# Softmax denominators moved from the first score pass to the second, with PSUM banks and the step lag re-divided

A Trainium2 kernel in Tile, reviewed for correctness before it was run.

## The reference

~~~python
import numpy as np
import jax
import jax.numpy as jnp
def _softmax(x, axis=-1):
    return jax.nn.softmax(x, axis=axis)
def _gelu(x):
    return jax.nn.gelu(x, approximate=True)
def _silu(x):
    return jax.nn.silu(x)
def _sigmoid(x):
    return jax.nn.sigmoid(x)
def _layernorm(x, axis=-1, eps=1e-05):
    m = jnp.mean(x, axis=axis, keepdims=True)
    v = jnp.var(x, axis=axis, keepdims=True)
    return (x - m) / jnp.sqrt(v + eps)
def _scatter_add(tgt, idx, src, axis=0):
    return tgt.at[idx].add(src)
def _segment_sum(src, seg, n):
    return jax.ops.segment_sum(src, seg, n)
kernel_name = 'mk_prb_d1_jaxref_r4_046dae'
def setup_inputs(seed: int=0):
    np.random.seed(seed)
    _w = jnp.asarray
    def _L0_attn_setup():
        import jax, jax.numpy as jnp
        import numpy as np
        D_MODEL = 1024
        N_HEADS = 32
        HEAD_DIM = D_MODEL // N_HEADS
        CLIP_QKV = 8.0
        ALIBI_BIAS_MAX = 8.0
        LN_EPS = 1e-05
        def _alibi_slopes(n_heads: int, bias_max: float) -> jnp.ndarray:
            next_pow2 = 2 ** int(np.ceil(np.log2(n_heads)))
            m = np.arange(1, next_pow2 + 1, dtype=np.float32) * (bias_max / next_pow2)
            slopes = 1.0 / np.power(2.0, m)
            if next_pow2 != n_heads:
                slopes = np.concatenate([slopes[1::2], slopes[::2]])[:n_heads]
            return jnp.asarray(slopes)
        def _layer_norm(x, w, b):
            mu = jnp.mean(x, axis=-1, keepdims=True)
            var = jnp.mean(jnp.square(x - mu), axis=-1, keepdims=True)
            return (x - mu) * jax.lax.rsqrt(var + LN_EPS) * w + b
        key = jax.random.key(seed)
        ks = jax.random.split(key, 3)
        B, S = (1, 512)
        hidden_states = jax.random.normal(ks[0], (B, S, D_MODEL), dtype=jnp.float32)
        Wqkv = jax.random.normal(ks[1], (3 * D_MODEL, D_MODEL), dtype=jnp.float32) * 0.02
        Wout = jax.random.normal(ks[2], (D_MODEL, D_MODEL), dtype=jnp.float32) * 0.02
        return {'hidden_states': hidden_states, 'Wqkv': Wqkv, 'q_ln_w': jnp.ones((D_MODEL,), jnp.float32), 'q_ln_b': jnp.zeros((D_MODEL,), jnp.float32), 'k_ln_w': jnp.ones((D_MODEL,), jnp.float32), 'k_ln_b': jnp.zeros((D_MODEL,), jnp.float32), 'Wout': Wout}
    _L0_attn_in = _L0_attn_setup()
    def _L0_ffn_setup():
        import jax, jax.numpy as jnp
        import numpy as np
        def binarize_weight(W):
            alpha = jnp.mean(jnp.abs(W), axis=tuple(range(1, W.ndim)), keepdims=True)
            return alpha * jnp.sign(W)
        key = jax.random.key(seed)
        k1, k2, k3 = jax.random.split(key, 3)
        B, S, D_IN, D_OUT = (4, 512, 1024, 1024)
        x = jax.random.normal(k1, (B, S, D_IN), dtype=jnp.float32)
        weight_real = jax.random.normal(k2, (D_OUT, D_IN), dtype=jnp.float32)
        bias = jax.random.normal(k3, (D_OUT,), dtype=jnp.float32)
        return {'x': x, 'weight_real': weight_real, 'bias': bias}
    _L0_ffn_in = _L0_ffn_setup()
    _d = {'L0_attn_hidden_states': _L0_attn_in['hidden_states'], 'L0_attn_Wqkv': _L0_attn_in['Wqkv'], 'L0_attn_q_ln_w': _L0_attn_in['q_ln_w'], 'L0_attn_q_ln_b': _L0_attn_in['q_ln_b'], 'L0_attn_k_ln_w': _L0_attn_in['k_ln_w'], 'L0_attn_k_ln_b': _L0_attn_in['k_ln_b'], 'L0_attn_Wout': _L0_attn_in['Wout'], 'L0_ffn_weight_real': _L0_ffn_in['weight_real'], 'L0_ffn_bias': _L0_ffn_in['bias']}
    _x0 = _d['L0_attn_hidden_states']
    _d['L0_attn_hidden_states'] = jax.random.normal(jax.random.fold_in(jax.random.key(seed), 1), (2, 1024, 1024), dtype=_x0.dtype)
    del _x0
    return _d
def reference(L0_attn_hidden_states, L0_attn_Wqkv, L0_attn_q_ln_w, L0_attn_q_ln_b, L0_attn_k_ln_w, L0_attn_k_ln_b, L0_attn_Wout, L0_ffn_weight_real, L0_ffn_bias):
    def _L0_attn_ref(hidden_states, Wqkv, q_ln_w, q_ln_b, k_ln_w, k_ln_b, Wout):
        import jax, jax.numpy as jnp
        import numpy as np
        D_MODEL = 1024
        N_HEADS = 32
        HEAD_DIM = D_MODEL // N_HEADS
        CLIP_QKV = 8.0
        ALIBI_BIAS_MAX = 8.0
        LN_EPS = 1e-05
        def _alibi_slopes(n_heads: int, bias_max: float) -> jnp.ndarray:
            next_pow2 = 2 ** int(np.ceil(np.log2(n_heads)))
            m = np.arange(1, next_pow2 + 1, dtype=np.float32) * (bias_max / next_pow2)
            slopes = 1.0 / np.power(2.0, m)
            if next_pow2 != n_heads:
                slopes = np.concatenate([slopes[1::2], slopes[::2]])[:n_heads]
            return jnp.asarray(slopes)
        def _layer_norm(x, w, b):
            mu = jnp.mean(x, axis=-1, keepdims=True)
            var = jnp.mean(jnp.square(x - mu), axis=-1, keepdims=True)
            return (x - mu) * jax.lax.rsqrt(var + LN_EPS) * w + b
        B, S, _ = hidden_states.shape
        qkv = jnp.einsum('bsd,ed->bse', hidden_states, Wqkv)
        qkv = jnp.clip(qkv, -CLIP_QKV, CLIP_QKV)
        q, k, v = jnp.split(qkv, [D_MODEL, 2 * D_MODEL], axis=-1)
        q = _layer_norm(q, q_ln_w, q_ln_b)
        k = _layer_norm(k, k_ln_w, k_ln_b)
        q = q.reshape(B, S, N_HEADS, HEAD_DIM)
        k = k.reshape(B, S, N_HEADS, HEAD_DIM)
        v = v.reshape(B, S, N_HEADS, HEAD_DIM)
        scale = HEAD_DIM ** (-0.5)
        scores = jnp.einsum('bqhd,bkhd->bhqk', q, k) * scale
        slopes = _alibi_slopes(N_HEADS, ALIBI_BIAS_MAX)
        pos = jnp.arange(S)
        rel = (pos[None, :] - pos[:, None]).astype(jnp.float32)
        scores = scores + slopes[None, :, None, None] * rel[None, None]
        causal = pos[None, :] <= pos[:, None]
        scores = jnp.where(causal[None, None], scores, jnp.float32(-1e+30))
        probs = jax.nn.softmax(scores, axis=-1)
        out = jnp.einsum('bhqk,bkhd->bqhd', probs, v).reshape(B, S, D_MODEL)
        return jnp.einsum('bsd,ed->bse', out, Wout)
    def _L0_ffn_ref(x, weight_real, bias):
        import jax, jax.numpy as jnp
        import numpy as np
        def binarize_weight(W):
            alpha = jnp.mean(jnp.abs(W), axis=tuple(range(1, W.ndim)), keepdims=True)
            return alpha * jnp.sign(W)
        W = binarize_weight(weight_real)
        return jnp.einsum('bsi,oi->bso', x, W) + bias
    x = L0_attn_hidden_states
    xn = _layernorm(x, axis=-1)
    x = x + _L0_attn_ref(xn, L0_attn_Wqkv, L0_attn_q_ln_w, L0_attn_q_ln_b, L0_attn_k_ln_w, L0_attn_k_ln_b, L0_attn_Wout) + _L0_ffn_ref(xn, L0_ffn_weight_real, L0_ffn_bias)
    return x
_drawn_inputs = setup_inputs
def setup_inputs(seed=0):
    import zlib
    import numpy as np
    out = dict(_drawn_inputs(seed))
    spreads = {'L0_attn_q_ln_w': (1.0, 0.6),
     'L0_attn_q_ln_b': (0.0, 0.8),
     'L0_attn_k_ln_w': (1.0, 0.6),
     'L0_attn_k_ln_b': (0.0, 0.8)}
    factors = {'L0_attn_Wqkv': 8.0, 'L0_attn_Wout': 8.0}
    for name, (base, spread) in spreads.items():
        noise = np.random.default_rng([zlib.crc32(name.encode()), seed]).standard_normal(out[name].shape)
        drawn = base * np.exp(spread * noise) if base else spread * noise
        out[name] = jnp.asarray(drawn.astype(out[name].dtype))
    for name, factor in factors.items():
        out[name] = (out[name] * factor).astype(out[name].dtype)
    return out
~~~

## The kernel before

This version passed the check below.

~~~python
from contextlib import ExitStack
import concourse.bass as bass
import concourse.tile as tile
from concourse import mybir
from concourse.masks import make_identity
from concourse._compat import with_exitstack
FP = mybir.dt.float32
FR = mybir.dt.float32r
BF = mybir.dt.bfloat16
AF = mybir.ActivationFunctionType
ALU = mybir.AluOpType
AX = mybir.AxisListType
N_HEADS = 32
HEAD_DIM = 32
CLIP_QKV = 8.0
ALIBI_BIAS_MAX = 8.0
EPS = 1e-5
MASKED = -3.0e38
LOWEST = -3.4e38
@with_exitstack
def parallel_block_kernel(
    ctx: ExitStack,
    tc: tile.TileContext,
    x: bass.AP,
    wqkv_t: bass.AP,
    q_w: bass.AP,
    q_b: bass.AP,
    k_w: bass.AP,
    k_b: bass.AP,
    wout_t: bass.AP,
    wffn_t: bass.AP,
    bias: bass.AP,
    out: bass.AP,
):
    nc = tc.nc
    B, S, D = x.shape
    P = 128
    NT = S // P
    NC = D // P
    HALF = 512
    NH2 = D // HALF
    G = 4
    NQB = S // HALF
    NQ = HALF // P
    LAG = 11
    RING = 18
    AHEAD, BEHIND = 40, 12
    PAIR, SHORT, TURN = 1.83, 2.06, 0.55
    PART, FOLD, SWITCH = 0.95 / 512, 0.3 / 512, 0.1
    QK_SCALE = HEAD_DIM ** (-0.5)
    slopes = [2.0 ** (-(h + 1) * ALIBI_BIAS_MAX / N_HEADS) for h in range(N_HEADS)]
    ctx.enter_context(tc.manual_schedule())
    const = ctx.enter_context(tc.tile_pool(name="const", bufs=1))
    big = ctx.enter_context(tc.tile_pool(name="big", bufs=1))
    wpool = ctx.enter_context(tc.tile_pool(name="w", bufs=RING))
    group = ctx.enter_context(tc.tile_pool(name="group", bufs=3))
    work = ctx.enter_context(tc.tile_pool(name="work", bufs=2))
    small = ctx.enter_context(tc.tile_pool(name="small", bufs=4))
    dram = ctx.enter_context(tc.tile_pool(name="dram", bufs=2, space=bass.MemoryType.DRAM))
    ps_s = ctx.enter_context(tc.tile_pool(name="ps_s", bufs=5, space=bass.MemoryType.PSUM))
    ps_f = ctx.enter_context(tc.tile_pool(name="ps_f", bufs=2, space=bass.MemoryType.PSUM))
    ps_o = ctx.enter_context(tc.tile_pool(name="ps_o", bufs=1, space=bass.MemoryType.PSUM))
    nc.scalar.preload_act_table_set("natural_log_exp_and_others")
    ident = const.tile([P, P], FP, tag="ident", name="ident")
    make_identity(nc, ident)
    ident_b = const.tile([P, P], BF, tag="ident_b", name="ident_b")
    nc.vector.tensor_copy(ident_b, ident)
    ones_b = const.tile([P, P], BF, tag="ones_b", name="ones_b")
    nc.vector.memset(ones_b, 1.0)
    mean_w = const.tile([P, P], FP, tag="mean_w", name="mean_w")
    nc.vector.memset(mean_w, 1.0 / D)
    eps_t = const.tile([P, 1], FP, tag="eps", name="eps_t")
    nc.vector.memset(eps_t, EPS)
    NO = NT
    rel = const.tile([P, S], FP, tag="rel", name="rel")
    behind = const.tile([P, P], FP, tag="behind", name="behind")
    pos = const.tile([P, G, NQ], FP, tag="pos", name="pos")
    off = const.tile([P, NO], FP, tag="off", name="off")
    kpos = const.tile([P, N_HEADS, NO], FP, tag="kpos", name="kpos")
    steep = const.tile([P, N_HEADS, 1], FP, tag="steep", name="steep")
    inv_q = const.tile([P, NC], FP, tag="inv_q", name="inv_q")
    lnp = const.tile([P, 4, NC], FP, tag="lnp", name="lnp")
    lnq = const.tile([P, 2, NC], FP, tag="lnq", name="lnq")
    alpha = const.tile([P, D], FP, tag="alpha", name="alpha")
    shift_b = const.tile([P, NQ, P], BF, tag="shift", name="shift_b")
    bias_bc = const.tile([P, D], FP, tag="bias_bc", name="bias_bc")
    def constants():
        for j, src in enumerate((q_w, q_b, k_w, k_b)):
            nc.sync.dma_start(lnp[:, j, :], src)
        yield 0.0
        nc.gpsimd.iota(
            rel,
            pattern=[[1, S]],
            base=-(S - P),
            channel_multiplier=-1,
            allow_small_or_imprecise_dtypes=True,
        )
        nc.gpsimd.affine_select(
            out=rel,
            in_=rel,
            compare_op=ALU.is_ge,
            fill=MASKED,
            base=S - P,
            pattern=[[-1, S]],
            channel_multiplier=1,
        )
        nc.gpsimd.memset(behind, 0.0)
        nc.gpsimd.affine_select(
            out=behind,
            in_=behind,
            compare_op=ALU.is_ge,
            fill=MASKED,
            base=0,
            pattern=[[1, P]],
            channel_multiplier=-1,
        )
        nc.gpsimd.iota(
            pos,
            pattern=[[0, G], [P, NQ]],
            base=-(HALF // 2),
            channel_multiplier=1,
            allow_small_or_imprecise_dtypes=True,
        )
        nc.gpsimd.iota(
            off,
            pattern=[[P, NO]],
            base=-(NT - NT // NQB) * P - HALF // 2,
            channel_multiplier=1,
            allow_small_or_imprecise_dtypes=True,
        )
        for h in range(N_HEADS):
            if h % 2 == 0:
                yield 0.0
            nc.gpsimd.tensor_scalar(kpos[:, h, :], off, slopes[h], None, ALU.mult)
            nc.vector.memset(steep[:, h, :], 1.0 / slopes[h])
            r0 = HEAD_DIM * (h % G)
            nc.vector.memset(
                inv_q[r0 : r0 + HEAD_DIM, h // G : h // G + 1], QK_SCALE / slopes[h]
            )
        for j in range(2):
            nc.vector.tensor_tensor(lnq[:, j, :], lnp[:, j, :], inv_q, ALU.mult)
        nc.gpsimd.memset(shift_b, 0.0)
        nc.gpsimd.dma_start(bias_bc, bias.partition_broadcast(P))
    stream = []
    for b in range(B):
        for what, e0 in (("k", D), ("q", 0), ("v", 2 * D)):
            stream.append((f"{what}{b}", wqkv_t, e0))
    stream.append(("f", wffn_t, 0))
    stream.append(("o", wout_t, 0))
    W = {}
    to_load = [
        (what, src, e0, n, c)
        for what, src, e0 in stream
        for n in range(NH2)
        for c in range(NC)
    ]
    def load_weights(count):
        for _ in range(min(count, len(to_load))):
            what, src, e0, n, c = to_load.pop(0)
            w = wpool.tile([P, HALF], FP, tag="w", name=f"w_{what}_{n}_{c}")
            nc.sync.dma_start(
                w, src[c * P : (c + 1) * P, e0 + n * HALF : e0 + (n + 1) * HALF]
            )
            W[what, n, c] = w
    done = set()
    sides = []
    def advance_sides():
        time = 0.0
        for s in list(sides):
            cost = next(s, None)
            if cost is None:
                sides.remove(s)
            else:
                time += cost
        return time
    def io_tile(name):
        return work.tile([P, D], FP, tag="io", name=name, bufs=5)
    def raw_tile(name):
        return work.tile([P, D], FP, tag="raw", name=name, bufs=3)
    def fill_tile(name):
        return ps_f.tile([P, HALF], FP, tag="f", name=name)
    def tokens(t):
        return slice(t * P, (t + 1) * P)
    def half(n):
        return slice(n * HALF, (n + 1) * HALF)
    kd, qd, vd, od, xd, part = ({} for _ in range(6))
    for b in range(B):
        for what, d in (("k", kd), ("q", qd), ("o", od), ("x", xd)):
            d[b] = dram.tile([NC, P, S], FP, tag=f"{what}d", name=f"{what}d_{b}")
        vd[b] = dram.tile([S, D], FP, tag="vd", name=f"vd_{b}")
        part[b] = dram.tile([S, D], FP, tag="part", name=f"part_{b}")
    def products(ps, lhs, what, n, last):
        for c in range(NC):
            nc.tensor.matmul(
                ps, lhs[:, c, :], W[what, n, c], start=(c == 0), stop=(c == NC - 1)
            )
            if last:
                load_weights(1)
            if c % 2 == 1 and c < NC - 1:
                yield PAIR
    def stats_of(src, what):
        stats = small.tile([P, NH2, 6], FP, tag="stats", name=f"stats_{what}")
        for n in range(NH2):
            nc.vector.bn_stats(stats[:, n, :], src[:, half(n)])
        return stats
    def spread(stats, what):
        mv = small.tile([P, 2], FP, tag="mv", name=f"mv_{what}")
        nc.vector.bn_aggr(mv, stats.rearrange("p n s -> p (n s)"))
        rstd = small.tile([P, 1], FP, tag="rstd", name=f"rstd_{what}")
        nc.scalar.activation(rstd, mv[:, 1:2], AF.Ln, bias=eps_t)
        nc.scalar.activation(rstd, rstd, AF.Exp, scale=-0.5)
        t = small.tile([P, 1], FP, tag="newton", name=f"newton_{what}")
        nc.gpsimd.tensor_tensor(t, rstd, rstd, ALU.mult)
        nc.gpsimd.tensor_scalar(mv[:, 1:2], mv[:, 1:2], EPS, -0.5, ALU.add, ALU.mult)
        nc.gpsimd.tensor_tensor(t, t, mv[:, 1:2], ALU.mult)
        nc.gpsimd.tensor_scalar(t, t, 1.5, None, ALU.add)
        nc.gpsimd.tensor_tensor(rstd, rstd, t, ALU.mult)
        return mv, rstd
    def transposed(src, c0, what):
        ps = ps_f.tile([P, 4, P], FP, tag="f", name=f"tr_{what}_{c0}")
        for j in range(4):
            nc.tensor.transpose(
                ps[:, j, :], src[:, (c0 + j) * P : (c0 + j + 1) * P], ident
            )
        return ps
    xT = {}
    xin = {}
    def load_x(b, t):
        xin[b, t] = io_tile(f"x_{b}_{t}")
        nc.sync.dma_start(xin[b, t], x[b, tokens(t), :])
    xn = {}
    def normalize_x(b, t):
        what = f"x{b}_{t}"
        src = xin.pop((b, t))
        stats = stats_of(src, what)
        mv, rstd = spread(stats, what)
        yield 0.0
        xn[b, t] = raw_tile(f"xn_{b}_{t}")
        nc.vector.tensor_scalar(
            xn[b, t], src, mv[:, 0:1], rstd, ALU.subtract, ALU.mult
        )
    def turn_x(b, t):
        if t == 0:
            xT[b] = big.tile([P, NC, S], FP, tag="big", name=f"xT_{b}")
        src = xn.pop((b, t))
        for c0 in range(0, NC, 4):
            ps = transposed(src, c0, f"x{b}_{t}")
            dst = xT[b][:, c0 : c0 + 4, tokens(t)]
            if c0 == 0:
                nc.scalar.copy(dst, ps)
            else:
                nc.vector.tensor_copy(dst, ps)
            yield TURN
        nc.gpsimd.dma_start(
            xd[b][:, :, tokens(t)].rearrange("c p s -> p c s"), xT[b][:, :, tokens(t)]
        )
    def layernorm(b, t):
        yield from normalize_x(b, t)
        yield 0.0
        yield from turn_x(b, t)
    def clip(dst, ps):
        nc.vector.tensor_scalar(dst, ps, -CLIP_QKV, CLIP_QKV, ALU.max, ALU.min)
    def to_channels(what, b, t, raw, par, at, d):
        name = f"{what}{b}_{t}"
        stats = stats_of(raw, name)
        mv, rstd = spread(stats, name)
        yield 0.0
        yield 0.0
        nc.vector.tensor_scalar(raw, raw, mv[:, 0:1], rstd, ALU.subtract, ALU.mult)
        yield 0.0
        dst = work.tile([P, NC, P], FP, tag="io", name=f"{what}T_{b}_{t}", bufs=5)
        for c0 in range(0, NC, 4):
            tr = transposed(raw, c0, name)
            for c in range(c0, c0 + 4):
                sc, bi = par[:, at, c : c + 1], par[:, at + 1, c : c + 1]
                if c0 == 0:
                    nc.scalar.activation(
                        dst[:, c, :], tr[:, c - c0, :], AF.Identity, bias=bi, scale=sc
                    )
                else:
                    nc.vector.tensor_scalar(
                        dst[:, c, :], tr[:, c - c0, :], sc, bi, ALU.mult, ALU.add
                    )
            yield TURN
        nc.gpsimd.dma_start(d[b][:, :, tokens(t)].rearrange("c p s -> p c s"), dst)
        if t == NT - 1:
            done.add((what, b))
    def keys_or_queries(what, b):
        par, at, d = (lnp, 2, kd) if what == "k" else (lnq, 0, qd)
        if what == "k":
            if b == 0:
                load_x(b, 0)
                load_weights(RING)
                load_x(b, 1)
                yield from normalize_x(b, 0)
            yield from turn_x(b, 0)
        for t in range(NT):
            if what == "k" and t + 1 < NT:
                sides.append(layernorm(b, t + 1))
                if t + 2 < NT:
                    load_x(b, t + 2)
            raw = raw_tile(f"{what}raw_{b}_{t}")
            lhs = xT[b][:, :, tokens(t)]
            for n in range(NH2):
                ps = fill_tile(f"mm_{what}{b}_{t}_{n}")
                yield from products(ps, lhs, f"{what}{b}", n, t == NT - 1)
                clip(raw[:, half(n)], ps)
                yield PAIR
            sides.append(to_channels(what, b, t, raw, par, at, d))
    def values(b):
        for t in range(NT):
            if t == NT - 1 and b + 1 < B:
                load_x(b + 1, 0)
                sides.append(normalize_x(b + 1, 0))
                load_x(b + 1, 1)
            dst = io_tile(f"v_{b}_{t}")
            for n in range(NH2):
                ps = fill_tile(f"mm_v{b}_{t}_{n}")
                yield from products(
                    ps, xT[b][:, :, tokens(t)], f"v{b}", n, t == NT - 1
                )
                clip(dst[:, half(n)], ps)
                yield PAIR
            nc.gpsimd.dma_start(vd[b][tokens(t), :], dst)
        done.add(("v", b))
    def binary_linear():
        sg = big.tile([P, NC, D], FR, tag="big", name="sg")
        order = [(n, c) for n in range(NH2) for c in range(NC)]
        size = {}
        def magnitude(a):
            n, c = order[a]
            w = W["f", n, c]
            size[a] = raw_tile(f"absw_{n}_{c}")
            nc.vector.scalar_tensor_tensor(
                size[a][:, :HALF], w, -1.0, w, ALU.mult, ALU.max
            )
            nc.scalar.activation(sg[:, c, half(n)], w, AF.Sign)
        magnitude(0)
        magnitude(1)
        for a, (n, c) in enumerate(order):
            if c == 0:
                ps = fill_tile(f"ps_a_{n}")
            if a + 2 < len(order):
                magnitude(a + 2)
            load_weights(1)
            nc.tensor.matmul(
                ps, mean_w, size.pop(a)[:, :HALF], start=(c == 0), stop=(c == NC - 1)
            )
            if c == NC - 1:
                nc.vector.tensor_copy(alpha[:, half(n)], ps)
            yield PAIR / 2
        every = [(b, t) for b in range(B) for t in range(NT)]
        ready = {}
        def prepare(b, t):
            xt = work.tile([P, NC, P], FP, tag="io", name=f"xt_{b}_{t}", bufs=5)
            nc.sync.dma_start(xt, xd[b][:, :, tokens(t)].rearrange("c p s -> p c s"))
            xr = io_tile(f"xr_{b}_{t}")
            nc.sync.dma_start(xr, x[b, tokens(t), :])
            yield 0.0
            nc.gpsimd.tensor_tensor(xr, xr, bias_bc, ALU.add)
            hl = []
            for c0 in range(0, NC, 4):
                two = work.tile(
                    [P, 2, 4, P], FR, tag="hl", name=f"hl_{b}_{t}_{c0}", bufs=3
                )
                high, low = two[:, 0, :, :], two[:, 1, :, :]
                whole = xt[:, c0 : c0 + 4, :]
                nc.vector.tensor_copy(high, whole)
                nc.vector.tensor_tensor(low, whole, high.bitcast(FP), ALU.subtract)
                hl.append(two)
                ready[b, t] = xr, hl
                yield 0.0
        for _ in prepare(*every[0]):
            pass
        for a, (b, t) in enumerate(every):
            xr, hl = ready.pop((b, t))
            if a + 1 < len(every):
                sides.append(prepare(*every[a + 1]))
            fo = raw_tile(f"fo_{b}_{t}")
            for n in range(NH2):
                ps = fill_tile(f"mm_f{b}_{t}_{n}")
                for m in range(2 * NC):
                    c = m // 2
                    nc.tensor.matmul(
                        ps,
                        hl[c // 4][:, m % 2, c % 4, :],
                        sg[:, c, half(n)],
                        start=(m == 0),
                        stop=(m == 2 * NC - 1),
                    )
                    if m == 7:
                        yield SHORT
                nc.vector.tensor_tensor(
                    fo[:, half(n)], ps, alpha[:, half(n)], ALU.mult
                )
                yield SHORT
            nc.gpsimd.tensor_tensor(xr, xr, fo, ALU.add)
            nc.gpsimd.dma_start(part[b][tokens(t), :], xr)
    def output(b, qb):
        ot, xr = {}, {}
        def load(t):
            ot[t] = work.tile([P, NC, P], FP, tag="io", name=f"ot_{b}_{t}", bufs=5)
            nc.sync.dma_start(ot[t], od[b][:, :, tokens(t)].rearrange("c p s -> p c s"))
            xr[t] = io_tile(f"po_{b}_{t}")
            nc.sync.dma_start(xr[t], part[b][tokens(t), :])
        while ("o", b, qb) not in done:
            yield None
        load(qb * NQ)
        for t in range(qb * NQ, (qb + 1) * NQ):
            if t + 1 < (qb + 1) * NQ:
                load(t + 1)
            for n in range(NH2):
                ps = fill_tile(f"mm_o{b}_{t}_{n}")
                yield from products(ps, ot[t], "o", n, False)
                dst = xr[t][:, half(n)]
                nc.vector.tensor_tensor(dst, dst, ps, ALU.add)
                yield PAIR
            nc.gpsimd.dma_start(out[b, tokens(t), :], xr[t])
    def pieces():
        for b in range(B):
            yield from keys_or_queries("k", b)
            yield from keys_or_queries("q", b)
            yield from values(b)
        yield from binary_linear()
        for b in range(B):
            for qb in range(NQB):
                yield from output(b, qb)
    left = {"pieces": pieces(), "time": 0.0}
    def fill(time):
        left["time"] += time
        while left["time"] > 0.0:
            cost = next(left["pieces"], None)
            if cost is None:
                left["time"] = 0.0
                break
            left["time"] -= cost + advance_sides()
    def fill_until(what):
        while what not in done:
            left["time"] = 0.0
            fill(0.01)
    st = {}
    def load_keys(b, qb, g):
        q = group.tile([P, HALF], FP, tag="q", name=f"qg_{b}_{qb}_{g}", bufs=5)
        nc.sync.dma_start(q, qd[b][g][:, half(qb)])
        k = []
        for n in range(qb + 1):
            k.append(group.tile([P, HALF], FP, tag="k", name=f"kg_{b}_{qb}_{g}_{n}", bufs=6))
            nc.sync.dma_start(k[n], kd[b][g][:, half(n)])
        st["q", b, qb, g], st["k", b, qb, g] = q, k
    def load_values(b, qb, g):
        v = []
        for n in range(qb + 1):
            v.append(
                group.tile([P, NQ, P], FP, tag="v", name=f"vg_{b}_{qb}_{g}_{n}", bufs=4)
            )
            nc.sync.dma_start(
                v[n],
                vd[b][half(n), g * P : (g + 1) * P].rearrange("(t p) d -> p t d", p=P),
            )
        st["v", b, qb, g] = v
    def open_block(*block):
        for what in ("mx", "nm", "den"):
            st[(what,) + block] = small.tile(
                [P, G, NQ], FP, tag=what, name=f"{what}_{block}", bufs=3
            )
    def first_scores(b, qb, g, i, k0):
        L = (i + 1) * P
        n = min(HALF, L - k0)
        q, k = st["q", b, qb, g], st["k", b, qb, g][k0 // HALF]
        at = i - qb * NQ
        for j in range(G):
            r = slice(32 * j, 32 * j + 32)
            ps = ps_s.tile([P, HALF], FP, tag="s", name=f"s1_{b}_{g}_{i}_{k0}_{j}")
            nc.tensor.matmul(
                ps[:, :n], q[r, tokens(at)], k[r, :n], start=True, stop=True
            )
            st["s1", j] = ps
        for j in range(G):
            ps = st.pop(("s1", j))
            if k0 == 0:
                st["pr", b, g, i, j] = work.tile(
                    [P, S], FP, tag="pr", name=f"pr_{b}_{g}_{i}_{j}", bufs=5
                )
            pr = st["pr", b, g, i, j]
            o0 = S - L + k0
            m = st["mx", b, qb, g][:, j, at : at + 1]
            nc.vector.tensor_tensor_reduce(
                out=pr[:, k0 : k0 + n],
                in0=ps[:, :n],
                in1=rel[:, o0 : o0 + n],
                scale=slopes[g * G + j],
                scalar=LOWEST if k0 == 0 else m,
                op0=ALU.add,
                op1=ALU.max,
                accum_out=m,
            )
        if k0 + n < L:
            return None
        nm, den = st["nm", b, qb, g], st["den", b, qb, g]
        nc.vector.tensor_scalar(
            nm[:, :, at], st["mx", b, qb, g][:, :, at], -1.0, None, ALU.mult
        )
        def sums():
            for j in range(G):
                pr = st.pop(("pr", b, g, i, j))
                nc.scalar.activation(
                    pr[:, :L],
                    pr[:, :L],
                    AF.Exp,
                    bias=nm[:, j, at : at + 1],
                    accum_out=den[:, j, at : at + 1],
                )
        return sums
    def shifts(b, qb, g):
        nm, den = st.pop(("nm", b, qb, g)), st.pop(("den", b, qb, g))
        st.pop(("mx", b, qb, g))
        nc.scalar.activation(den, den, AF.Ln)
        yield True
        sh = small.tile([P, G, NQ], FP, tag="sh", name=f"sh_{b}_{qb}_{g}", bufs=2)
        nc.vector.tensor_tensor(sh, nm, den, ALU.subtract)
        nc.vector.tensor_tensor(sh, sh, steep[:, g * G : (g + 1) * G, :].to_broadcast([P, G, NQ]), ALU.mult)
        nc.vector.tensor_tensor(sh, sh, pos, ALU.subtract)
        sb = shift_b.rearrange("p i (j r) -> p j i r", j=G)
        for n in range(3):
            nc.vector.tensor_copy(sb[:, :, :, n], sh)
            if n < 2:
                nc.vector.tensor_tensor(sh, sh, sb[:, :, :, n], ALU.subtract)
        yield True
        ps = ps_f.tile([P, NQ, P], BF, tag="f", name=f"trs_{b}_{qb}_{g}")
        for i in range(NQ):
            nc.tensor.transpose(ps[:, i, :], shift_b[:, i, :], ident_b)
        rows = small.tile([P, HALF], BF, tag="rows", name=f"rows_{b}_{qb}_{g}", bufs=4)
        nc.vector.tensor_copy(rows, ps.rearrange("p i q -> p (i q)"))
        st["rows", b, qb, g] = rows
    def second_scores(b, qb, g, kt):
        q0 = max(kt * P - qb * HALF, 0)
        n = HALF - q0
        q, rows = st["q", b, qb, g], st["rows", b, qb, g]
        k = st["k", b, qb, g][kt // NQ]
        banks = [
            ps_s.tile([P, HALF], FP, tag="s", name=f"s2_{b}_{g}_{qb}_{kt}_{j}")
            for j in range(G)
        ]
        for j in range(G):
            r = slice(32 * j, 32 * j + 32)
            nc.tensor.matmul(
                banks[j][:, :n], k[r, tokens(kt % NQ)], q[r, q0:], start=True, stop=False
            )
        for j in range(G):
            r = slice(32 * j, 32 * j + 3)
            nc.tensor.matmul(
                banks[j][:, :n], ones_b[r, :], rows[r, q0:], start=False, stop=True
            )
        a = kt - qb * NQ + NT - NQ
        for j in range(G):
            if kt >= qb * NQ:
                nc.vector.tensor_tensor(banks[j][:, :P], banks[j][:, :P], behind, ALU.add)
        for j in range(G):
            h = g * G + j
            pT = work.tile(
                [P, HALF], FP, tag="pT", name=f"pT_{b}_{g}_{qb}_{kt}_{j}", bufs=8
            )
            nc.scalar.activation(
                pT[:, :n],
                banks[j][:, :n],
                AF.Exp,
                bias=kpos[:, h, a : a + 1],
                scale=slopes[h],
            )
            st["pT", j] = pT
    def weigh_values(b, qb, g, kt):
        q0 = max(kt * P - qb * HALF, 0)
        n = HALF - q0
        last = (qb + 1) * NQ - 1
        if kt == 0:
            st["o"] = ps_o.tile([P, HALF], FP, tag="o", name=f"o_{b}_{g}_{qb}")
        po = st["o"]
        v = st["v", b, qb, g][kt // NQ]
        for j in range(G):
            nc.tensor.matmul(
                po[32 * j : 32 * j + 32, q0:],
                v[:, kt % NQ, 32 * j : 32 * j + 32],
                st.pop(("pT", j))[:, :n],
                start=(kt == 0),
                stop=(kt == last),
            )
        if kt == last:
            ot = work.tile([P, HALF], FP, tag="ot", name=f"o_{b}_{g}_{qb}")
            nc.vector.tensor_copy(ot, st.pop("o"))
            nc.gpsimd.dma_start(od[b][g][:, half(qb)], ot)
            if g == NC - 1:
                done.add(("o", b, qb))
    blocks = [(b, qb, g) for b in range(B) for qb in range(NQB) for g in range(NC)]
    first, second, opens, closes, weighs = [], [], {}, {}, {}
    for b, qb, g in blocks:
        opens[len(first)] = b, qb, g
        weighs[len(second) + LAG] = b, qb, g
        for i in range(qb * NQ, (qb + 1) * NQ):
            for k0 in range(0, (i + 1) * P, HALF):
                first.append((b, qb, g, i, k0))
        for kt in range((qb + 1) * NQ):
            second.append((b, qb, g, kt))
        closes[len(first)] = b, qb, g
    steps = len(first) + LAG + 1
    def time_of(n):
        time = 0.0
        if n < len(first):
            i, k0 = first[n][3:]
            time += min(HALF, (i + 1) * P - k0) * PART + SWITCH
        for m, part_ in ((n - LAG, PART + FOLD), (n - LAG - 1, PART)):
            if 0 <= m < len(second):
                qb, kt = second[m][1], second[m][3]
                time += (HALF - max(kt * P - qb * HALF, 0)) * part_ + SWITCH
        return time
    middle = len(first) // B + LAG
    proj = NT * NH2 * NC / 2 * PAIR
    shares = []
    for n0, n1, fills in (
        (0, middle, 3 * proj + AHEAD * PAIR + 6 * NT * TURN),
        (middle, steps, 1.5 * proj + NC * PAIR + B * NT * 4 * SHORT - BEHIND * PAIR),
    ):
        shares.append((fills + sum(time_of(n) for n in range(n0, n1))) / (n1 - n0))
    sides.append(constants())
    fill_until(("q", 0))
    load_keys(*blocks[0])
    fill(proj - AHEAD * PAIR)
    sums, chains = None, []
    for n in range(steps):
        if n + 4 in opens:
            block = opens[n + 4]
            fill_until(("q", block[0]))
            load_keys(*block)
        if n + 2 in weighs:
            block = weighs[n + 2]
            fill_until(("v", block[0]))
            load_values(*block)
        free = max(shares[n >= middle] - time_of(n), 0.0)
        if n < len(first):
            if n in opens:
                open_block(*opens[n])
            held = first_scores(*first[n])
        else:
            held = None
        if sums is not None:
            sums()
        sums = held
        for c in list(chains):
            if next(c, None) is None:
                chains.remove(c)
        if n in closes:
            chains.append(shifts(*closes[n]))
            next(chains[-1])
        fill(free / 2)
        m = n - LAG
        if 0 <= m - 1 < len(second):
            weigh_values(*second[m - 1])
        if 0 <= m < len(second):
            second_scores(*second[m])
        fill(free / 2)
    fill(float("inf"))
_OUT = ((2, 1024, 1024), "float32")
def kernel(**inputs):
    import numpy as _np
    import concourse.bacc as _bacc
    import concourse.tile as _tile
    from concourse import mybir as _mybir
    from concourse.bass_utils import run_bass_kernel_spmd as _run
    def given(name):
        return _np.asarray(inputs[name])
    def columns(name):
        return _np.ascontiguousarray(given(name).reshape(-1, 128).T)
    def transposed(name):
        return _np.ascontiguousarray(given(name).T)
    laid = {
        "x": _np.ascontiguousarray(given("L0_attn_hidden_states")),
        "wqkv_t": transposed("L0_attn_Wqkv"),
        "q_w": columns("L0_attn_q_ln_w"),
        "q_b": columns("L0_attn_q_ln_b"),
        "k_w": columns("L0_attn_k_ln_w"),
        "k_b": columns("L0_attn_k_ln_b"),
        "wout_t": transposed("L0_attn_Wout"),
        "wffn_t": transposed("L0_ffn_weight_real"),
        "bias": _np.ascontiguousarray(given("L0_ffn_bias")),
    }
    nc = _bacc.Bacc("TRN2", target_bir_lowering=False, num_devices=1)
    arrays, args = {}, []
    for name, a in laid.items():
        arrays[f"in_{name}_dram"] = a
        args.append(
            nc.dram_tensor(
                f"in_{name}_dram", a.shape, _mybir.dt.from_np(a.dtype), kind="ExternalInput"
            ).ap()
        )
    shape, dtype = _OUT
    args.append(
        nc.dram_tensor(
            "out_dram", shape, _mybir.dt.from_np(_np.dtype(dtype)), kind="ExternalOutput"
        ).ap()
    )
    with _tile.TileContext(nc) as tc:
        parallel_block_kernel(tc, *args)
    r = _run(nc, [arrays], core_ids=[0])
    return r.results[0]["out_dram"]
~~~

## The change

The first score pass now only finds each query's row maximum, in units of score divided by slope, so its exponentials, its logarithm and the `pr` buffers go away. The second pass produces unnormalised probabilities. GpSimd adds them over the key tiles into the tile of `kt == 0`, a matmul with `ones` sums that tile over partitions, and `divide` multiplies the attention output by the reciprocal. Scores get six PSUM banks and the filler work one, with the filler borrowing score banks while it runs alone; `LAG` falls from 11 to 9.

~~~diff
--- before.py
+++ after.py
@@ -41,9 +41,9 @@
     NH2 = D // HALF
     G = 4
     NQB = S // HALF
     NQ = HALF // P
-    LAG = 11
+    LAG = 9
     RING = 18
     AHEAD, BEHIND = 40, 12
     PAIR, SHORT, TURN = 1.83, 2.06, 0.55
     PART, FOLD, SWITCH = 0.95 / 512, 0.3 / 512, 0.1
@@ -56,18 +56,20 @@
     group = ctx.enter_context(tc.tile_pool(name="group", bufs=3))
     work = ctx.enter_context(tc.tile_pool(name="work", bufs=2))
     small = ctx.enter_context(tc.tile_pool(name="small", bufs=4))
     dram = ctx.enter_context(tc.tile_pool(name="dram", bufs=2, space=bass.MemoryType.DRAM))
-    ps_s = ctx.enter_context(tc.tile_pool(name="ps_s", bufs=5, space=bass.MemoryType.PSUM))
-    ps_f = ctx.enter_context(tc.tile_pool(name="ps_f", bufs=2, space=bass.MemoryType.PSUM))
+    ps_s = ctx.enter_context(tc.tile_pool(name="ps_s", bufs=6, space=bass.MemoryType.PSUM))
+    ps_f = ctx.enter_context(tc.tile_pool(name="ps_f", bufs=1, space=bass.MemoryType.PSUM))
     ps_o = ctx.enter_context(tc.tile_pool(name="ps_o", bufs=1, space=bass.MemoryType.PSUM))
     nc.scalar.preload_act_table_set("natural_log_exp_and_others")
     ident = const.tile([P, P], FP, tag="ident", name="ident")
     make_identity(nc, ident)
     ident_b = const.tile([P, P], BF, tag="ident_b", name="ident_b")
     nc.vector.tensor_copy(ident_b, ident)
     ones_b = const.tile([P, P], BF, tag="ones_b", name="ones_b")
     nc.vector.memset(ones_b, 1.0)
+    ones = const.tile([P, HEAD_DIM], FP, tag="ones", name="ones")
+    nc.vector.memset(ones, 1.0)
     mean_w = const.tile([P, P], FP, tag="mean_w", name="mean_w")
     nc.vector.memset(mean_w, 1.0 / D)
     eps_t = const.tile([P, 1], FP, tag="eps", name="eps_t")
     nc.vector.memset(eps_t, EPS)
@@ -76,9 +78,8 @@
     behind = const.tile([P, P], FP, tag="behind", name="behind")
     pos = const.tile([P, G, NQ], FP, tag="pos", name="pos")
     off = const.tile([P, NO], FP, tag="off", name="off")
     kpos = const.tile([P, N_HEADS, NO], FP, tag="kpos", name="kpos")
-    steep = const.tile([P, N_HEADS, 1], FP, tag="steep", name="steep")
     inv_q = const.tile([P, NC], FP, tag="inv_q", name="inv_q")
     lnp = const.tile([P, 4, NC], FP, tag="lnp", name="lnp")
     lnq = const.tile([P, 2, NC], FP, tag="lnq", name="lnq")
     alpha = const.tile([P, D], FP, tag="alpha", name="alpha")
@@ -131,9 +132,8 @@
         for h in range(N_HEADS):
             if h % 2 == 0:
                 yield 0.0
             nc.gpsimd.tensor_scalar(kpos[:, h, :], off, slopes[h], None, ALU.mult)
-            nc.vector.memset(steep[:, h, :], 1.0 / slopes[h])
             r0 = HEAD_DIM * (h % G)
             nc.vector.memset(
                 inv_q[r0 : r0 + HEAD_DIM, h // G : h // G + 1], QK_SCALE / slopes[h]
             )
@@ -176,9 +176,13 @@
     def io_tile(name):
         return work.tile([P, D], FP, tag="io", name=name, bufs=5)
     def raw_tile(name):
         return work.tile([P, D], FP, tag="raw", name=name, bufs=3)
+    def score_bank(name):
+        return ps_s.tile([P, HALF], FP, tag="s", name=name)
     def fill_tile(name):
+        if left["alone"]:
+            return score_bank(name)
         return ps_f.tile([P, HALF], FP, tag="f", name=name)
     def tokens(t):
         return slice(t * P, (t + 1) * P)
     def half(n):
@@ -216,9 +220,9 @@
         nc.gpsimd.tensor_scalar(t, t, 1.5, None, ALU.add)
         nc.gpsimd.tensor_tensor(rstd, rstd, t, ALU.mult)
         return mv, rstd
     def transposed(src, c0, what):
-        ps = ps_f.tile([P, 4, P], FP, tag="f", name=f"tr_{what}_{c0}")
+        ps = ps_s.tile([P, 4, P], FP, tag="s", name=f"tr_{what}_{c0}")
         for j in range(4):
             nc.tensor.transpose(
                 ps[:, j, :], src[:, (c0 + j) * P : (c0 + j + 1) * P], ident
             )
@@ -424,9 +428,9 @@
         yield from binary_linear()
         for b in range(B):
             for qb in range(NQB):
                 yield from output(b, qb)
-    left = {"pieces": pieces(), "time": 0.0}
+    left = {"pieces": pieces(), "time": 0.0, "alone": True}
     def fill(time):
         left["time"] += time
         while left["time"] > 0.0:
             cost = next(left["pieces"], None)
@@ -458,90 +462,60 @@
                 vd[b][half(n), g * P : (g + 1) * P].rearrange("(t p) d -> p t d", p=P),
             )
         st["v", b, qb, g] = v
     def open_block(*block):
-        for what in ("mx", "nm", "den"):
-            st[(what,) + block] = small.tile(
-                [P, G, NQ], FP, tag=what, name=f"{what}_{block}", bufs=3
-            )
+        st[("mx",) + block] = small.tile(
+            [P, G, NQ], FP, tag="mx", name="mx_{}_{}_{}".format(*block), bufs=3
+        )
     def first_scores(b, qb, g, i, k0):
         L = (i + 1) * P
         n = min(HALF, L - k0)
         q, k = st["q", b, qb, g], st["k", b, qb, g][k0 // HALF]
         at = i - qb * NQ
+        banks = [score_bank(f"s1_{b}_{g}_{i}_{k0}_{j}") for j in range(G)]
         for j in range(G):
             r = slice(32 * j, 32 * j + 32)
-            ps = ps_s.tile([P, HALF], FP, tag="s", name=f"s1_{b}_{g}_{i}_{k0}_{j}")
             nc.tensor.matmul(
-                ps[:, :n], q[r, tokens(at)], k[r, :n], start=True, stop=True
-            )
-            st["s1", j] = ps
-        for j in range(G):
-            ps = st.pop(("s1", j))
-            if k0 == 0:
-                st["pr", b, g, i, j] = work.tile(
-                    [P, S], FP, tag="pr", name=f"pr_{b}_{g}_{i}_{j}", bufs=5
-                )
-            pr = st["pr", b, g, i, j]
+                banks[j][:, :n], q[r, tokens(at)], k[r, :n], start=True, stop=True
+            )
+        for j in range(G):
             o0 = S - L + k0
             m = st["mx", b, qb, g][:, j, at : at + 1]
+            sums = work.tile(
+                [P, HALF], FP, tag="sums", name=f"sums_{b}_{g}_{i}_{k0}_{j}", bufs=1
+            )
             nc.vector.tensor_tensor_reduce(
-                out=pr[:, k0 : k0 + n],
-                in0=ps[:, :n],
+                out=sums[:, :n],
+                in0=banks[j][:, :n],
                 in1=rel[:, o0 : o0 + n],
-                scale=slopes[g * G + j],
+                scale=1.0,
                 scalar=LOWEST if k0 == 0 else m,
                 op0=ALU.add,
                 op1=ALU.max,
                 accum_out=m,
             )
-        if k0 + n < L:
-            return None
-        nm, den = st["nm", b, qb, g], st["den", b, qb, g]
-        nc.vector.tensor_scalar(
-            nm[:, :, at], st["mx", b, qb, g][:, :, at], -1.0, None, ALU.mult
-        )
-        def sums():
-            for j in range(G):
-                pr = st.pop(("pr", b, g, i, j))
-                nc.scalar.activation(
-                    pr[:, :L],
-                    pr[:, :L],
-                    AF.Exp,
-                    bias=nm[:, j, at : at + 1],
-                    accum_out=den[:, j, at : at + 1],
-                )
-        return sums
     def shifts(b, qb, g):
-        nm, den = st.pop(("nm", b, qb, g)), st.pop(("den", b, qb, g))
-        st.pop(("mx", b, qb, g))
-        nc.scalar.activation(den, den, AF.Ln)
-        yield True
+        mx = st.pop(("mx", b, qb, g))
         sh = small.tile([P, G, NQ], FP, tag="sh", name=f"sh_{b}_{qb}_{g}", bufs=2)
-        nc.vector.tensor_tensor(sh, nm, den, ALU.subtract)
-        nc.vector.tensor_tensor(sh, sh, steep[:, g * G : (g + 1) * G, :].to_broadcast([P, G, NQ]), ALU.mult)
-        nc.vector.tensor_tensor(sh, sh, pos, ALU.subtract)
+        nc.vector.scalar_tensor_tensor(sh, mx, -1.0, pos, ALU.mult, ALU.subtract)
         sb = shift_b.rearrange("p i (j r) -> p j i r", j=G)
         for n in range(3):
             nc.vector.tensor_copy(sb[:, :, :, n], sh)
             if n < 2:
                 nc.vector.tensor_tensor(sh, sh, sb[:, :, :, n], ALU.subtract)
         yield True
-        ps = ps_f.tile([P, NQ, P], BF, tag="f", name=f"trs_{b}_{qb}_{g}")
+        ps = ps_s.tile([P, NQ, P], BF, tag="s", name=f"trs_{b}_{qb}_{g}")
         for i in range(NQ):
             nc.tensor.transpose(ps[:, i, :], shift_b[:, i, :], ident_b)
         rows = small.tile([P, HALF], BF, tag="rows", name=f"rows_{b}_{qb}_{g}", bufs=4)
-        nc.vector.tensor_copy(rows, ps.rearrange("p i q -> p (i q)"))
+        nc.scalar.copy(rows, ps.rearrange("p i q -> p (i q)"))
         st["rows", b, qb, g] = rows
     def second_scores(b, qb, g, kt):
         q0 = max(kt * P - qb * HALF, 0)
         n = HALF - q0
         q, rows = st["q", b, qb, g], st["rows", b, qb, g]
         k = st["k", b, qb, g][kt // NQ]
-        banks = [
-            ps_s.tile([P, HALF], FP, tag="s", name=f"s2_{b}_{g}_{qb}_{kt}_{j}")
-            for j in range(G)
-        ]
+        banks = [score_bank(f"s2_{b}_{g}_{qb}_{kt}_{j}") for j in range(G)]
         for j in range(G):
             r = slice(32 * j, 32 * j + 32)
             nc.tensor.matmul(
                 banks[j][:, :n], k[r, tokens(kt % NQ)], q[r, q0:], start=True, stop=False
@@ -557,9 +531,9 @@
                 nc.vector.tensor_tensor(banks[j][:, :P], banks[j][:, :P], behind, ALU.add)
         for j in range(G):
             h = g * G + j
             pT = work.tile(
-                [P, HALF], FP, tag="pT", name=f"pT_{b}_{g}_{qb}_{kt}_{j}", bufs=8
+                [P, HALF], FP, tag="pT", name=f"pT_{b}_{g}_{qb}_{kt}_{j}", bufs=16
             )
             nc.scalar.activation(
                 pT[:, :n],
                 banks[j][:, :n],
@@ -567,8 +541,13 @@
                 bias=kpos[:, h, a : a + 1],
                 scale=slopes[h],
             )
             st["pT", j] = pT
+            if kt == 0:
+                st["sum", b, qb, g, j] = pT
+            else:
+                part_sum = st["sum", b, qb, g, j][:, q0:]
+                nc.gpsimd.tensor_tensor(part_sum, part_sum, pT[:, :n], ALU.add)
     def weigh_values(b, qb, g, kt):
         q0 = max(kt * P - qb * HALF, 0)
         n = HALF - q0
         last = (qb + 1) * NQ - 1
@@ -585,22 +564,38 @@
                 stop=(kt == last),
             )
         if kt == last:
             ot = work.tile([P, HALF], FP, tag="ot", name=f"o_{b}_{g}_{qb}")
-            nc.vector.tensor_copy(ot, st.pop("o"))
-            nc.gpsimd.dma_start(od[b][g][:, half(qb)], ot)
-            if g == NC - 1:
-                done.add(("o", b, qb))
+            nc.scalar.copy(ot, st.pop("o"))
+            st["ot", b, qb, g] = ot
+    def divide(b, qb, g):
+        ps = score_bank(f"den_{b}_{g}_{qb}")
+        for j in range(G):
+            nc.tensor.matmul(
+                ps[32 * j : 32 * j + 32, :],
+                ones,
+                st.pop(("sum", b, qb, g, j)),
+                start=True,
+                stop=True,
+            )
+        inv = work.tile([P, HALF], FP, tag="inv", name=f"inv_{b}_{g}_{qb}", bufs=1)
+        nc.vector.reciprocal(inv, ps)
+        ot = st.pop(("ot", b, qb, g))
+        nc.gpsimd.tensor_tensor(ot, ot, inv, ALU.mult)
+        nc.gpsimd.dma_start(od[b][g][:, half(qb)], ot)
+        if g == NC - 1:
+            done.add(("o", b, qb))
     blocks = [(b, qb, g) for b in range(B) for qb in range(NQB) for g in range(NC)]
-    first, second, opens, closes, weighs = [], [], {}, {}, {}
+    first, second, opens, closes, weighs, ends = [], [], {}, {}, {}, {}
     for b, qb, g in blocks:
         opens[len(first)] = b, qb, g
         weighs[len(second) + LAG] = b, qb, g
         for i in range(qb * NQ, (qb + 1) * NQ):
             for k0 in range(0, (i + 1) * P, HALF):
                 first.append((b, qb, g, i, k0))
         for kt in range((qb + 1) * NQ):
             second.append((b, qb, g, kt))
+        ends[len(second) - 1] = b, qb, g
         closes[len(first)] = b, qb, g
     steps = len(first) + LAG + 1
     def time_of(n):
         time = 0.0
@@ -623,41 +618,40 @@
     sides.append(constants())
     fill_until(("q", 0))
     load_keys(*blocks[0])
     fill(proj - AHEAD * PAIR)
-    sums, chains = None, []
-    for n in range(steps):
+    left["alone"] = False
+    chains = []
+    for n in range(steps + 1):
         if n + 4 in opens:
             block = opens[n + 4]
             fill_until(("q", block[0]))
             load_keys(*block)
         if n + 2 in weighs:
             block = weighs[n + 2]
             fill_until(("v", block[0]))
             load_values(*block)
-        free = max(shares[n >= middle] - time_of(n), 0.0)
-        if n < len(first):
-            if n in opens:
-                open_block(*opens[n])
-            held = first_scores(*first[n])
-        else:
-            held = None
-        if sums is not None:
-            sums()
-        sums = held
-        for c in list(chains):
-            if next(c, None) is None:
-                chains.remove(c)
         if n in closes:
             chains.append(shifts(*closes[n]))
             next(chains[-1])
+        if n in opens:
+            open_block(*opens[n])
+        if n < len(first):
+            first_scores(*first[n])
+        for c in chains:
+            next(c, None)
+        chains = []
+        m = n - LAG
+        if m - 2 in ends:
+            divide(*ends[m - 2])
+        free = max(shares[n >= middle] - time_of(n), 0.0)
         fill(free / 2)
-        m = n - LAG
         if 0 <= m - 1 < len(second):
             weigh_values(*second[m - 1])
         if 0 <= m < len(second):
             second_scores(*second[m])
         fill(free / 2)
+    left["alone"] = True
     fill(float("inf"))
 _OUT = ((2, 1024, 1024), "float32")
 def kernel(**inputs):
     import numpy as _np
~~~

## The check

The check is the build for the chip, then a run in the instruction-level simulator with its race detector on. The run must end, and the outputs must be finite and agree with the reference within bounds. The ways it can end:

A. it passes
B. a data race: two accesses to the same memory (SBUF, PSUM or DRAM) that nothing orders, a PSUM bank conflict among them
C. a semaphore race: a wait that different increments can meet, or an increment or clear that is not ordered with a wait and can change what the wait sees
D. deadlock or hang: instructions wait on each other for ever, whether the build finds the cycle, the simulator stops, or the run times out
E. NaN or inf turns up in an output or on the way
F. wrong values: finite, but they differ from the reference by more than the check allows
G. a read of memory that was never written or still holds another tile's data, or an access out of bounds
H. the build refuses the kernel: no space, an operand or instruction that the hardware rules do not allow, or a check of the builder such as low-precision accumulation
I. the chip stops the program with an error

## The review, before the run

**In-place sum on the first `pT` tile (least trusted).** `st["sum", b, qb, g, j] = pT` aliases the tile that `weigh_values` reads for `kt == 0`.
- The first add into it comes in `second_scores` for `kt == 1`. In that step `weigh_values(*second[m - 1])` runs before `second_scores(*second[m])`, so the matmul reads the clean tile first and Tile orders the later write behind that read.
- For `kt == 0`, `q0` is 0 and `n` is 512, so all columns are written. Later adds use `[:, q0:]` against `pT[:, :n]`, which are the same queries.

**`pT` slots, 16.**
- The four sum tiles live from `kt == 0` to `divide`, two steps after the block's last score step.
- One step before `divide`, the next block takes four new tiles. The last `pT` of the old block has already been weighed and added. About 8 to 12 tiles are live at once, under 16.
- This needs slots to come from a free pool. Strict rotation would return to a live sum slot after 16 allocations and would deadlock the build. Tile allocates from a free pool, so the count holds.

**Lag.**
- `first` and `second` have equal lengths per block, 4 and 8. A block that starts at s makes its `rows` at s+4 or s+8, before second scores at s+9.
- `q` peaks at 5 of 5 and `k` at 6 of 6, for example four short blocks plus two tiles of a long one. A shorter lag only shortens these lives.
- `v` loads move with the lag and peak at 3 of 4.

**Loop end.** The last `divide` needs m-2 = len(second)-1, so n = len(first)+LAG+1 = `steps`. `range(steps + 1)` reaches it. Every `("o", b, qb)` is therefore set before `fill(float("inf"))`, and the None yield in `output` cannot end the work early.

**PSUM.**
- The banks are 6+1+1 = 8.
- Score calls use four banks and finish with them inside the call. `transposed`, `trs` and `den` each use one and consume it before the next yield.
- A projection tile left open when `alone` turns False holds one bank, giving 5 of 6, or 2 beside a transpose.
- `ps_f` with one buffer suffices: projections, `ps_a`, `mm_f` and outputs each read their tile before opening the next, and no side generator calls `fill_tile`.
- `divide` writes four 32-partition quadrants of one bank with `start=True`. The Trainium skill's PSUM page says the clear covers only the written quadrants, and each group is a single matmul. `weigh_values` already uses this layout.

**SBUF.** `pr` gave back 20 KiB. `pT` takes 16 more, `sums` 2 and `inv` 2, an exact trade. `ones` replaces `steep` at 128 bytes, and `nm` and `den` are gone.

**Single buffers.** `sums` is written only by VectorE and never read. `inv` is written and consumed inside one `divide`. `ot` has two slots and lives about one step plus its DMA. `ps_o` is copied out one step before the next block's first weighing.

**Algebra.**
- `q` already carries QK_SCALE/slope, so `scale=1.0` gives max/slope.
- `sh = -mx - pos` is the old shift without the logarithm, and `steep` is rightly unneeded.
- The exponent is `slope*(qk + sh) + kpos`, at most about zero. The diagonal key survives, so each denominator is near 1 or more. A shift error cancels between numerator and denominator.
- Masked values near -3e38 stay finite, and `LOWEST` lies below them.

**Initialisation.** `mx` gets all 16 columns before `shifts` pops it. `shift_b` is zeroed in `constants`, well before use.

**Operands.** GpSimd touches only SBUF. The `scalar_tensor_tensor` argument order matches its use in `magnitude`. The ScalarE copy of the bf16 transposes into bf16 `rows` is exact, and bf16 reads from PSUM are legal.

**Engine order.** Each cross-engine wait points to earlier program text: scores, exp, add, ones-matmul, reciprocal, multiply, DMA. No cycle is visible.

**Tracked traffic.** `od` is written by `divide` and read only after `done`, and Tile orders the DRAM tile accesses.

Chances: A 80%, B 3%, C 1%, D 7%, E 1%, F 3%, G 2%, H 2%, I 1%.

Forecast: A

## The result

The version passed the check. It also gave the right result on a Trainium2 chip.

## Why

The `kt == 0` tile of `pT`, which the change made longer-lived and shared, is read by the value matmul before it is rewritten in code order. Tile turns that order into waits, and every wait points to earlier work. None of the slips below was run.

**Sum tile shared with the value matmul.** `st["sum", b, qb, g, j] = pT` makes the `kt == 0` tile both matmul operand and accumulator. `weigh_values(*second[m - 1])` stands before `second_scores(*second[m])`, so the `kt == 0` matmul comes before the first `nc.gpsimd.tensor_tensor(part_sum, part_sum, pT[:, :n], ALU.add)`. Tile holds the GpSimd write behind the matmul's read. Moving only that call one step further would not show the hazard: `st["pT", j]` keeps one tile per head, and `divide` would look up `ot` before it exists and fail while the kernel is being built. If each key tile's `pT` had its own entry, and weighing and `divide` each trailed one step further, the `kt == 0` matmul would multiply the value rows by partial sums. With the loop also one trip longer, the result would be finite and wrong, with no race to report, since Tile would order the accesses.

**`pT` slots.** The sum tiles live until `divide`, two steps after the block's last scores. One step earlier the next block takes four tiles. Counting four sums, four just weighed and four new gives 12 of 16. The count needs slots from a free pool. A `qb == 1` block has eight key tiles, so its `kt == 4` tiles are allocations 17 to 20. Strict rotation would give them the sum slots, which only the later `divide` releases.

**The lag.** The lists `first` and `second` both have 192 entries, with 4 or 8 per block in each. A long block starting at step s closes at s+8, where its `rows` tile is made, and is first used at s+9. `LAG = 8` would still find `rows` earlier in the same step. `LAG = 7` would look up `st["rows", b, qb, g]` before it exists and fail while the kernel is being built. Shortening the lag also shortens the lives of `q` and `k`, which fit at 5 of 5 and 6 of 6.

**The last trip.** `steps` is 192 + 9 + 1 = 202. The final `divide` needs m - 2 = 191, so n = 202, and `for n in range(steps + 1)` reaches it. With `range(steps)` the entry `("o", 1, 1)` would never join `done`. `output` would yield None, `fill(float("inf"))` would stop, and the last 512 rows of `out` would stay unwritten.

**PSUM.** The pools hold 6 + 1 + 1 = 8 banks. A score call takes four and emits their readers before returning. A projection tile opened in a score bank before `left["alone"] = False` leaves five. The single filler bank is enough because each accumulation is read out in code order before the next tile is opened. Moving `transposed` to `ps_s` matters here: a side generator can run while a projection holds the filler bank, and would otherwise need that bank itself.

**SBUF.** Dropping `pr` frees 5 × 4 KiB. Eight more `pT` slots take 16 KiB, and `sums` and `inv` take 2 KiB each.

**Numbers.** The first pass takes the maximum of qk + rel in units of score over slope. The shift is `-mx - pos`, and the bias `kpos` adds slope times key position. The exponent is therefore slope × (qk + rel - max). It is about zero at the row's maximum, so the denominator is at least about 1. The same exponentials feed numerator and denominator, so a small shift error cancels. In `divide` the ones-matmul gives head j's sums on partitions 32j to 32j+31, which are head j's rows in `ot`.

**Not settled.** The pass covers the whole version. No run isolates a part, shows how much slack 16 slots or six banks leave, or tells whether the kernel became faster.

## On a chip

The Trainium skill's PSUM page says the chip does not guard the accumulation bits, and that a kernel inherits the bits earlier kernels left, so only a comparison against a reference exposes a mistake. The run on a Trainium2 chip gave the right result; no run shown tells how it behaves after other kernels or over many runs.

## The review in hindsight

The forecast was right. The deciding step was: "In that step `weigh_values(*second[m - 1])` runs before `second_scores(*second[m])`, so the matmul reads the clean tile first". It closed the new hazard with the order of two calls. The count of n = `steps` for the last `divide` closed another place where a small slip would have lost output.

One reason was incomplete though its conclusion holds: "The diagonal key survives, so each denominator is near 1 or more". The diagonal key's exponent may lie far below zero. The denominator is bounded because the row's maximum key has an exponent of about zero, which follows from subtracting `mx`.

The review rested its slot count on a free pool and stated that Tile allocates from one. It still gave a deadlock 7%, its largest chance after a pass. The pass fits free-pool allocation, since strict rotation would have put `kt == 4` on the slots of `kt == 0`.

## What to carry to other kernels

When a tile becomes an accumulator in place, find its other reader and check that this read comes before the first update in code order; Tile keeps that order but cannot tell that the order itself is wrong. When a stage is added behind a pipelined loop, compute the trip that serves the last item and compare it with the loop bound. When one tile of a tag outlives its neighbours, count the live tiles at the handover between blocks and check whether the count relies on slots coming from a free pool, since strict rotation can come round to the slot of the tile that is still live.
